# A change to a kernel

A Trainium2 kernel in raw Bass. Each change is traced through the code before it is run; then its result is given, and at the end why.

## The inputs

From the reference program:

~~~python
kernel_name = 'mk_conv_attn_hybrid_d4_conv_nhwc256_r4_23a715'
~~~

The reference program's inputs, by name, type and shape:

~~~text
x: float32 [4, 16, 16, 64]
L0_conv_wq: float32 [64, 8]
L0_conv_bq: float32 [8]
L0_conv_wk: float32 [64, 8]
L0_conv_bk: float32 [8]
L0_conv_wv: float32 [64, 64]
L0_conv_bv: float32 [64]
L0_conv_wo: float32 [64, 64]
L0_conv_bo: float32 [64]
L1_conv_wq: float32 [64, 64]
L1_conv_bq: float32 [64]
L1_conv_wk: float32 [64, 64]
L1_conv_bk: float32 [64]
L1_conv_wv: float32 [64, 64]
L1_conv_bv: float32 [64]
L1_conv_rpb: float32 [8, 13, 13]
L2_ffn_Wr: float32 [64, 8]
L2_ffn_br: float32 [8]
L2_ffn_W1: float32 [8, 64, 128]
L2_ffn_b1: float32 [8, 128]
L2_ffn_W2: float32 [8, 128, 64]
L2_ffn_b2: float32 [8, 64]
L2_ffn_gamma: float32 [64]
L2_ffn_beta: float32 [64]
L3_attn_att_w: float32 [192]
L3_attn_z_w: float32 [64, 128]
L3_attn_z_b: float32 [64]
L3_attn_r_w: float32 [64, 128]
L3_attn_r_b: float32 [64]
L3_attn_f_w: float32 [64, 128]
L3_attn_f_b: float32 [64]
L3_ffn_gate_w: float32 [64, 8]
L3_ffn_gate_b: float32 [8]
L3_ffn_w1: float32 [8, 64, 256]
L3_ffn_b1: float32 [8, 256]
L3_ffn_w2: float32 [8, 256, 64]
L3_ffn_b2: float32 [8, 64]
~~~

## The kernel

This version passes the check below. Parts that the changes do not touch are left out, as marked.

~~~python
from contextlib import ExitStack
import numpy as np
import concourse.bass as bass
from concourse import mybir
P = 128
B, HW, C = 4, 16, 64
N = HW * HW
TB = N // P
T = B * TB
C1 = C + 1
D0 = C // 8
NH, HD, WIN = 8, 8, 7
SPAN = (P // HW + WIN // 2) * HW
OFF = (0, N - SPAN)
NT = 9
KS = NT * HD
VW = 32
MASKED = -1e30
WARM = {"start": 9, "weights": 2, "stacks": 8, "b_norm": 12, "logits": 2, "loads": 4, "routing": 10,
# ... lines 20 to 23 left out
QUAD = 4
# ... lines 25 to 28 left out
E3, F3 = 8, 256
CAP3 = -(-B * N * 5 // (4 * E3))
SLOTS = E3 * CAP3
HALF = SLOTS // P // 2
LN_EPS = 1e-5
F32, F32R, BF16, I32, U32 = (mybir.dt.float32, mybir.dt.float32r, mybir.dt.bfloat16,
# ... lines 35 to 37 left out
AX = mybir.AxisListType
def window_start(i):
    return min(max(i - WIN // 2, 0), HW - WIN)
def columns(*pairs):
    at, where = 0, {}
    for name, width in pairs:
# ... lines 44 to 50 stand in the diff
                   ("gate", E3), ("fb2", E3))
def hybrid_kernel(nc, x, xt, w8, w0, wa, w3, w2a, w2b, cst, bias_q, bias_k, lnw, out):
    ctx = ExitStack()
    with ctx:
        def sb(name, shape, dt=F32):
            return ctx.enter_context(nc.sbuf_tensor(name, shape, dt))
        sems = {}
        def sem(name):
            if name not in sems:
# ... lines 60 to 67 stand in the diff
        identb = sb("identb", [P, P], BF16)
        onesb = sb("onesb", [P, P], BF16)
        bias_mem = sb("bias_mem", [P, 2 * NH * TB * SPAN])
        mid_mem = sb("mid_mem", [P, 7232 + (2 * QUAD - 3) * TB * SPAN])
        half_mem = sb("half_mem", [P, 4992])
        stack_mem = sb("stack_mem", [P, B * NH * N])
        taken = {}
        def view(mem, *shape):
            at = taken.get(id(mem), 0)
            size = int(np.prod(shape[1:]))
            taken[id(mem)] = at + size
            v = mem[0:shape[0], at:at + size]
            if len(shape) == 3:
                return v.rearrange("p (a b) -> p a b", a=shape[1])
            return v.rearrange("p (a b c) -> p a b c", a=shape[1], b=shape[2]) if len(shape) == 4 else v
        def view16(mem, *shape):
            at = taken.get(id(mem), 0)
# ... lines 85 to 96 left out
        mhalf = sb("mhalf", [P, T])
        ident = Cs[:, CST["ident"]]
        X = sb("X", [P, T, C])
        VX = sb("VX", [P, T, C1])
        XT = sb("XT", [C1, B * N])
        A0 = sb("A0", [C1, C1])
        Wvo = sb("Wvo", [C1, C])
        G0 = sb("G0", [C1, B * N])
        S_P = sb("S_P", [P, B, TB, N])
        S_PT = sb("S_PT", [P, B, TB, N])
        nmax = sb("nmax", [P, T])
# ... lines 108 to 121 stand in the diff
        QS, KSt = [stack_mem[0:KS, k * words:(k + 1) * words].bitcast(BF16)
                   .rearrange("r (b h n) -> r b h n", b=B, h=NH) for k in range(2)]
        V1 = view(mid_mem, P, T, NH, VW)
        nm1 = sb("nm1", [P, B, NH, TB], BF16)
        diag1 = view16(half_mem, P, 2, NH, TB * P)
        U1 = view(mid_mem, P, 3, TB * SPAN)
        P1 = view(mid_mem, P, 2 * QUAD, TB * SPAN)
        CT1 = view(mid_mem, P, 2, 512)
        rz1 = sb("rz1", [P, 2, TB * 2, 4])
        ctx1 = sb("ctx1", [P, 2, TB * 2, 4, HD])
# ... lines 132 to 134 left out
        LN_STEPS = [("a", TB * b, TB) for b in range(B)] + \
# ... lines 136 to 209 left out
        SB = view(bias_mem, P, T * P)
        ZT = XHL[:, :, :, :].rearrange("p t k c -> p (t k c)")
        y3 = view(mid_mem, P, T, C)
        sat3 = view(mid_mem, P, T, C)
        nan3 = view(mid_mem, P, T, C)
        wild3 = view(mid_mem, P, T, C)
        Y6 = view(mid_mem, P, T, C)
# ... lines 217 to 219 left out
        def normed(engine, s, b):
            half = b // (B // 2)
            if (s, half) in ON_ACT:
                engine.wait_ge(sem("xn_act"), B // 2 * ON_ACT.index((s, half)) + b % (B // 2) + 1)
# ... lines 224 to 252 stand in the diff
            for b in range(0, B, 2):
                sp.wait_ge(sem("y6"), b + 2)
                for k in range(2):
                    sp.dma_start(o_t[b + k], Y6[:, TB * (b + k):TB * (b + k) + TB, :]) \
                        .then_inc(sem("out_stored"), 16)
            sp.wait_ge(sem("out_stored"), 16 * B)
        @block.sync
        def _(sp):
            sp.dma_start(XT[:, :], xt).then_inc(sem("xt_landed"), 16)
            sp.dma_start(Cs[:, :], cst).then_inc(sem("cst_landed"), 16)
            sp.dma_start(X[:, :, :], x.rearrange("b (q p) c -> p (b q) c", p=P)).then_inc(sem("x_landed"), 16)
# ... lines 264 to 277 stand in the diff
            sp.dma_start(W3s[:, :, :], w3).then_inc(sem("w3_landed"), 16)
            sp.dma_start(W2B[:, :, :, :], w2b).then_inc(sem("w2b_landed"), 16)
            final(sp)
        @block.gpsimd
# ... lines 282 to 287 stand in the diff
                pool.memset(tile, value).then_inc(sem("pool_const"), 1)
            pool.wait_ge(sem("cst_landed"), 16)
# ... lines 290 to 309 stand in the diff
                    (mean2[C:C1, :], 1.0), (ones4[:, :], 1.0), (loads1[:, :], float(N))]):
                if k:
                    pool.wait_ge(sem("later_const"), k)
                pool.memset(tile, value).then_inc(sem("later_const"), 1)
            pool.tensor_copy(prefixb[:, :], Cs[:, CST["prefix"]]).then_inc(sem("later_const"), 1)
            def rstd(s, half=0):
# ... lines 316 to 318 left out
                pool.tensor_tensor(ln_rs[s][:, t], ln_ve[s][:, t], mhalf[:, t], ALU.pow).then_inc(sem("ln_rs"), 1)
                if (s, half) in ON_ACT:
                    pool.wait_ge(sem("ln_rs"), n + 1)
                    pool.wait_ge(sem("ln_nm"), ON_ACT.index((s, half)) + 1)
                    pool.tensor_tensor(ln_nb[s][:, t], ln_nm[s][:, t], ln_rs[s][:, t], ALU.mult) \
# ... lines 324 to 353 left out
            pool.tensor_tensor(SD[:, :, :], ident.unsqueeze(1).to_broadcast([P, T, P]),
                               sid[:, :].unsqueeze(2).to_broadcast([P, T, P]), ALU.mult).then_inc(sem("sd"), 1)
            for h in range(2):
                t = slice(h * T // 2, (h + 1) * T // 2)
                pool.wait_ge(sem("y3"), h + 1)
                pool.tensor_tensor(Y6[:, t, :], y3[:, t, :], X5[:, t, :], ALU.add).then_inc(sem("sum3"), 1)
        @block.tensor
        def _(pe):
            def keep_warm(n, idle):
                for _ in range(n):
                    pe.matmul(idle[:, :].rearrange("p (k q) -> p k q", k=4), onesb[:, :],
                              onesb[:, :].unsqueeze(1).to_broadcast([P, 4, P]), start=True, stop=True)
# ... lines 366 to 374 left out
            def scores(b, lhs, rhs):
                for q in range(TB):
                    last = pe.matmul(bank[4 + b % 2][:, q * N:q * N + N], lhs[:, b * N + q * P:b * N + q * P + P],
                                     rhs[:, b * N:b * N + N], start=True, stop=True)
                return last
            def transpose_p(b):
                for k in range(TB):
                    for q in range(TB):
                        last = pe.transpose(bank[6 + b % 2][:, k * N + q * P:k * N + q * P + P],
                                            S_P[:, b, q, k * P:k * P + P], ident)
                return last
            def attend(b, values, width):
                for k in range(TB):
                    last = pe.matmul(bank[2 + b % 2][0:width, 0:N], values[:, TB * b + k, 0:width],
                                     S_PT[:, b, k, :], start=(k == 0), stop=(k == TB - 1))
                return last
            pe.wait_ge(sem("xt_landed"), 16)
            pe.wait_ge(sem("scaled"), 1)
# ... lines 393 to 463 stand in the diff
                    dst = bank[n % 2][:, q * SPAN:q * SPAN + SPAN]
                    pe.matmul(dst, QS[:, b, h, q * P:q * P + P], KSt[:, b, h, OFF[q]:OFF[q] + SPAN],
                              start=True, stop=False)
                    last = pe.matmul(dst, identb[:, :], biasQb[:, h, q * SPAN:q * SPAN + SPAN],
# ... lines 468 to 491 left out
            def attend1(quad):
                b, half = divmod(quad, NH // QUAD)
                pe.wait_ge(sem("p1"), QUAD * (quad + 1))
                if quad == 0:
                    pe.wait_ge(sem("v1"), 1)
# ... lines 497 to 535 left out
            def self_attention_c(lhs, hand_on, warm, middle):
                for i in range(B + 5):
                    keep_warm(warm.get(i, 0), bank[7])
                    if 0 <= i - 2 < B:
# ... lines 540 to 543 left out
                        scores(b, lhs, XF["c"]).then_inc(sem("att_s"), 1)
# ... lines 545 to 556 left out
                    if 0 <= i - 4 < B:
# ... lines 558 to 561 left out
                        attend(b, XN["c"], C1).then_inc(sem("att_ct_p"), 1)
# ... lines 563 to 575 left out
            for i in range(B + 2):
# ... lines 577 to 585 left out
                if 0 <= i - 1 < B:
# ... lines 587 to 592 left out
                    scores(b, XF["a"], XF["a"]).then_inc(sem("a_s"), 1)
# ... lines 594 to 706 left out
            def turn_y(half):
                if half == 0:
                    pe.wait_ge(sem("sb"), 2)
                pe.wait_ge(sem("yt"), E3 // 2 * (half + 1))
# ... lines 711 to 718 left out
                    pe.wait_ge(sem("sb"), 2)
# ... lines 720 to 772 left out
        def _(act):
            act.dma_start(W8[:, :], w8).then_inc(sem("w8_landed"), 16)
            act.dma_start(W0s[:, :], w0).then_inc(sem("w0_landed"), 16)
            act.wait_ge(sem("a0"), 1)
# ... lines 777 to 810 stand in the diff
                    if n >= 2 * QUAD and n % QUAD == 0:
                        act.wait_ge(sem("av1"), n // QUAD - 1)
                    if h in PE_HEADS:
                        act.wait_ge(sem("s1"), n + 1)
                        act.activation(P1[:, n % (2 * QUAD), :], bank[2 + n % 2][:, 0:TB * SPAN], ACT.Exp) \
                            .then_inc(sem("p1"), 1)
                    else:
                        act.wait_ge(sem("u1"), by_dve(n) + 1)
                        act.activation(P1[:, n % (2 * QUAD), :], U1[:, n % 3, :], ACT.Exp).then_inc(sem("p1"), 1)
                m = n - LAG - 1
                if m >= 0 and m % NH == NH - 1:
# ... lines 822 to 825 left out
                    act.activation(CT1[:, b % 2, :], bank[4 + b % 2][:, :], ACT.Copy).then_inc(sem("ct1"), 1)
            def apply_act(s, src, half):
                act.wait_ge(sem("ln_nb"), ON_ACT.index((s, half)) + 1)
                for t in range(half * T // 2, (half + 1) * T // 2):
                    last = act.activation(XN[s][:, t, 0:C], src[:, t, :], ACT.Identity,
                                          bias=ln_nb[s][:, t:t + 1], scale=ln_rs[s][:, t:t + 1])
                    if t % TB == TB - 1:
                        last.then_inc(sem("xn_act"), 1)
            def attention_act_c(nm, dn, ct, width):
                for i in range(B + 6):
# ... lines 836 to 844 left out
                    if 0 <= i - 2 < B:
                        b = i - 2
                        act.wait_ge(sem("att_nm"), b + 1)
                        for q in range(TB):
                            t = TB * b + q
                            act.activation(S_P[:, b, q, :], bank[4 + b % 2][:, q * N:q * N + N], ACT.Exp,
                                           bias=nm[:, t:t + 1], scale=1.0,
# ... lines 852 to 865 left out
            for i in range(B + 1):
# ... lines 867 to 870 left out
                if i >= 1:
                    b = i - 1
                    act.wait_ge(sem("a_s"), b + 1)
                    act.activation(S_PT[:, b, :, :].rearrange("p k q -> p (k q)"), bank[4 + b % 2][:, :], ACT.Exp,
                                   scale=float(C) ** -0.5).then_inc(sem("a_exp"), 1)
# ... lines 876 to 889 left out
            act.wait_ge(sem("pool_const"), 3)
            act.activation(table[:, :], mhalf[0:1, 0:1], ACT.Gelu).then_inc(sem("table"), 1)
# ... lines 892 to 895 left out
            for i in range(0, B * TOPK, TOPK):
                e = act.value_load(slot_e[0:1, i:i + 1], min_val=0, max_val=E2 - 1)
                act.activation(W1sel[:, i, :], WAs[:, bass.ds(e * F2, F2)], ACT.Copy).then_inc(sem("sel_a"), 1)
# ... lines 899 to 909 left out
            for b in range(B):
                act.wait_ge(sem("d_xf_p"), b + 1)
                act.activation(XF["d"][0:C, b * N:b * N + N], bank[b][0:C, 0:N], ACT.Copy).then_inc(sem("d_xf"), 1)
# ... lines 913 to 917 left out
            act.activation(ex3[:, :, :], d3[:, :, :], ACT.Exp).then_inc(sem("ex3"), 1)
            act.wait_ge(sem("sb_p"), 1)
            for h in range(2):
                act.activation(SB[:, h * 512:h * 512 + 512], bank[6 + h][:, :], ACT.Copy).then_inc(sem("sb"), 1)
            act.wait_ge(sem("gathered"), T)
            for c, at, width in ((0, 0, 512), (2, 1024, 256)):
                act.activation(XB[:, at:at + width], bank[c][:, 0:width], ACT.Copy).then_inc(sem("xb"), 1)
# ... lines 925 to 929 left out
            for e in range(E3 + 1):
                if e < E3:
# ... lines 932 to 934 left out
                    act.activation(H3[:, e % 3, 0, :], UP3[0][e % 2][:, 0:CAP3], ACT.Relu,
                                   bias=Cs[:, CST["fb1"]][:, 2 * e:2 * e + 1]).then_inc(sem("h3"), 1)
                if e == 5:
                    y_high(0)
                if e >= 1:
                    f = e - 1
                    act.wait_ge(sem("down3"), f + 1)
                    act.activation(YT[:, f * CAP3:f * CAP3 + CAP3], bank[f % 2][0:C, 0:CAP3], ACT.Identity,
                                   bias=WAs[0:C, WA["fb2"]][:, f:f + 1]).then_inc(sem("yt"), 1)
            y_high(1)
            act.wait_ge(sem("scattered"), SLOTS // P)
            act.activation(ZT[:, 0:512], bank[6][:, :], ACT.Copy).then_inc(sem("zt"), 1)
            for h in range(2):
                t = slice(h * T // 2, (h + 1) * T // 2)
                act.wait_ge(sem("y3"), h + 1)
                act.activation(wild3[:, t, :], y3[:, t, :], ACT.Abs, scale=0.0).then_inc(sem("wild3"), 1)
        @block.vector
        def _(dve):
            steps = [0]
            def counted(ins):
                steps[0] += 1
                ins.then_inc(sem("vector_step"), 1)
                return steps[0]
            def then(ins):
                dve.wait_ge(sem("vector_step"), counted(ins))
            dve.memset(onesb[:, :], 1.0).then_inc(sem("onesb"), 1)
            dve.wait_ge(sem("onesb"), 1)
# ... lines 962 to 1027 stand in the diff
                                  bank[n % 2][:, 0:TB * SPAN].rearrange("p (q k) -> p q k", q=TB),
                                  AX.X, ALU.max, negate=True).then_inc(sem("nm1"), 1)
            def biased(n):
                dve.wait_ge(sem("s1"), n + 1)
                if n == 0:
# ... lines 1033 to 1035 left out
                dve.tensor_tensor(U1[:, n % 3, :], bank[2 + n % 2][:, 0:TB * SPAN], biasK[:, n % NH, :], ALU.add) \
                    .then_inc(sem("u1"), 1)
            def finish1_reciprocal(b):
                dve.wait_ge(sem("turn1"), b + 1)
                v = bank[6][:, :].rearrange("p (j g w) -> p j g w", j=2 * TB, g=4)
                counted(dve.reciprocal(rz1[:, b % 2, :, :], v[:, :, :, HD]))
            def finish1_divide(b):
                v = bank[6][:, :].rearrange("p (j g w) -> p j g w", j=2 * TB, g=4)
                dve.wait_ge(sem("vector_step"), steps[0])
# ... lines 1045 to 1053 left out
            def blocks_of(s, k):
                n = LN_STEPS.index((s, k * T // 2, T // 2) if s != "a" else (s, TB * k, TB))
                first, blocks = LN_STEPS[n][1:]
# ... lines 1057 to 1062 left out
            def aggregate(s, k):
                blocks, n = blocks_of(s, k)
                t = slice(blocks[0], blocks[-1] + 1)
                dve.wait_ge(sem("vector_step"), steps[0])
# ... lines 1067 to 1070 left out
                dve.tensor_scalar(ln_ve[s][:, t], ln_mv[s][:, t, 1], LN_EPS, None, ALU.add).then_inc(sem("ln_ve"), 1)
# ... lines 1072 to 1074 left out
            def stats(s, src, ready, count, k):
# ... lines 1076 to 1111 left out
            def maxima_c(b):
                dve.wait_ge(sem("att_s"), b + 1)
                t = slice(TB * b, TB * b + TB)
                rows = bank[4 + b % 2][:, :].rearrange("p (q k) -> p q k", q=TB)
                dve.tensor_reduce(nmaxc[:, t], rows, AX.X, ALU.max, negate=True).then_inc(sem("att_nm"), 1)
# ... lines 1117 to 1138 left out
            dve.tensor_scalar(mean2[0:C, :], msum[:, :], 1.0 / N, None, ALU.mult).then_inc(sem("mean2"), 1)
            dve.wait_ge(sem("r_logits"), 1)
            dve.tensor_reduce(col[:, 0:1], bank[4][0:B, 0:E2], AX.X, ALU.max, negate=True).then_inc(sem("r_nm"), 1)
            dve.wait_ge(sem("r_exp"), 1)
            then(dve.reciprocal(col[:, 2:3], col[:, 1:2]))
            dve.tensor_scalar(lg[:, 1, :], lg[:, 0, :], col[:, 2:3], None, ALU.mult).then_inc(sem("r_rw"), 1)
# ... lines 1145 to 1149 left out
            dve.tensor_reduce(col[:, 3:4], lg[:, 3, :], AX.X, ALU.max, negate=True).then_inc(sem("r_nm"), 1)
# ... lines 1151 to 1154 left out
            dve.tensor_scalar(col[:, 6:7], lg[:, 6, 0:1], -1.0, None, ALU.mult).then_inc(sem("r_nm"), 1)
            then(dve.max_index(top_i[:, :], lg[:, 6, :], lg[:, 5, :]))
            id4 = ident[0:B, 0:B].unsqueeze(2).to_broadcast([B, B, TOPK])
            dve.tensor_tensor(spread[:, 1, :, :], top_i[:, 0:TOPK].unsqueeze(1).to_broadcast([B, B, TOPK]), id4,
                              ALU.mult).then_inc(sem("r_spread"), 1)
# ... lines 1160 to 1162 left out
            dve.tensor_tensor(spread[:, 0, :, :], lg[:, 7, 4:4 + TOPK].unsqueeze(1).to_broadcast([B, B, TOPK]), id4,
                              ALU.mult).then_inc(sem("r_spread"), 1)
# ... lines 1165 to 1185 left out
            for i in range(B + 1):
# ... lines 1187 to 1193 left out
                if i >= 1:
                    b = i - 1
                    dve.wait_ge(sem("u_turned"), b + 1)
                    dve.tensor_tensor(U[:, TB * b:TB * b + TB, :],
                                      bank[6 + b % 2][:, 0:TB * C].rearrange("p (q c) -> p q c", q=TB),
                                      XN["b"][:, TB * b:TB * b + TB, 0:C], ALU.add).then_inc(sem("u"), 1)
                if i == B - 1:
                    stats("u", U, "u", B // 2, 0)
            def x4_of(half):
# ... lines 1203 to 1209 left out
                dve.tensor_tensor(X4[:, t, :], un[:, t, :], X3b[:, t, :], ALU.add).then_inc(sem("x4"), 1)
# ... lines 1211 to 1217 left out
            def x5_of(b):
# ... lines 1219 to 1225 left out
                dve.scalar_tensor_tensor(out=X5[:, t, :], in0=gs[:, t, :], scalar=0.5, in1=X4[:, t, :],
                                         op0=ALU.mult, op1=ALU.add).then_inc(sem("x5"), 1)
# ... lines 1228 to 1248 left out
            rows = bank[4][:, 0:T * E3].rearrange("p (t e) -> p t e", t=T)
# ... lines 1250 to 1252 left out
            dve.tensor_tensor(d3[:, :, :], rows, per_expert(mx3[:, :]), ALU.subtract).then_inc(sem("d3"), 1)
            dve.wait_ge(sem("d3"), 1)
            rev = Cs[:, CST["rev"]].rearrange("p (t e) -> p t e", t=T)
            first = Cs[:, CST["first"]].rearrange("p (t e) -> p t e", t=T)
# ... lines 1257 to 1266 left out
            dve.tensor_copy(twice[:, :], Cs[:, CST["twice"]]).then_inc(sem("xl"), 1)
# ... lines 1268 to 1271 left out
            dve.scalar_tensor_tensor(out=sid[:, :], in0=number[:, :], scalar=float(CAP3), in1=sid[:, :],
                                     op0=ALU.is_le, op1=ALU.mult).then_inc(sem("sid"), 1)
# ... lines 1274 to 1287 left out
            dve.wait_ge(sem("sb"), 2)
# ... lines 1289 to 1294 left out
            def y_low(half):
                j = slice(half * HALF, (half + 1) * HALF)
                dve.wait_ge(sem("yh"), half + 1)
                dve.tensor_tensor(YHL[:, j, 1, :], TURN_Y[half][:, 0:HALF * C].rearrange("p (j c) -> p j c", j=HALF),
                                  YHL[:, j, 0, :].bitcast(F32), ALU.subtract).then_inc(sem("yl"), 1)
            for e in range(E3):
# ... lines 1301 to 1303 left out
                dve.tensor_scalar(H3[:, e % 3, 1, :], UP3[1][e % 2][:, 0:CAP3],
                                  Cs[:, CST["fb1"]][:, 2 * e + 1:2 * e + 2], 0.0, ALU.add, ALU.max).then_inc(sem("h3_v"), 1)
# ... lines 1306 to 1317 left out
            for h, t in enumerate(halves):
                dve.wait_ge(sem("z_turned"), h + 1)
                dve.tensor_tensor(y3[:, t, :], bank[h][:, 0:T // 2 * C].rearrange("p (q c) -> p q c", q=T // 2),
                                  gate3[:, t].unsqueeze(2).to_broadcast([P, T // 2, C]), ALU.mult).then_inc(sem("y3"), 1)
            for h, t in enumerate(halves):
                dve.wait_ge(sem("y3"), h + 1)
                then(dve.tensor_tensor(nan3[:, t, :], y3[:, t, :], y3[:, t, :], ALU.is_equal))
                then(dve.scalar_tensor_tensor(out=sat3[:, t, :], in0=y3[:, t, :], scalar=1e4, in1=nan3[:, t, :],
                                              op0=ALU.min, op1=ALU.mult))
                then(dve.scalar_tensor_tensor(out=sat3[:, t, :], in0=sat3[:, t, :], scalar=-1e4, in1=X5[:, t, :],
                                              op0=ALU.max, op1=ALU.add))
# ... lines 1329 to 1331 left out
def pack(pairs, where, rows, width):
    a = np.zeros((rows, width), np.float32)
    for name, value in pairs.items():
        a[:value.shape[0], where[name]] = value
# ... lines 1336 to 1343 stand in the diff
    start = np.array([window_start(i) for i in range(HW)])
    n = np.arange(N)
    i, j = n // HW, n % HW
    ok = (i[None] >= start[i][:, None]) & (i[None] < start[i][:, None] + WIN) & \
         (j[None] >= start[j][:, None]) & (j[None] < start[j][:, None] + WIN)
    full = np.full((NH, N, N), MASKED, np.float32)
    qi, ki = np.nonzero(ok)
# ... lines 1351 to 1353 left out
        k[:, :, s, :] = full[:, OFF[s]:OFF[s] + SPAN, s * P:s * P + P].transpose(2, 0, 1)
    return q.reshape(P, NH, TB * SPAN), k.reshape(P, NH, TB * SPAN)
def kernel(**inputs):
    import concourse.bacc as bacc
# ... lines 1358 to 1370 stand in the diff
        "fb1": a["L3_ffn_b1"].reshape(E3, 2, P).transpose(2, 0, 1).reshape(P, E3 * 2),
        "twice": np.tile(np.eye(C, dtype=np.float32), (2, 1)),
        "slot": (1 + p[:, None] + P * np.arange(10)[None]).astype(np.float32),
    }, CST, P, CST_W)
    w8 = np.concatenate([with_bias(a["L0_conv_wq"], a["L0_conv_bq"]).T,
                         with_bias(a["L0_conv_wk"], a["L0_conv_bk"]).T], 1)
    wvT = np.zeros((C1, C1), np.float32)
    wvT[:C] = with_bias(a["L0_conv_wv"], a["L0_conv_bv"]).T
# ... lines 1379 to 1386 stand in the diff
    att = a["L3_attn_att_w"]
    y3 = np.zeros((C1, C1), np.float32)
    y3[np.arange(C), np.arange(C)] = att[2 * C:]
    y3[C, :C] = att[C:2 * C]
    y3[:C, C] = att[:C]
    gw = np.concatenate([a["L3_attn_z_w"], a["L3_attn_r_w"], a["L3_attn_f_w"]], 0)
    gbias = np.concatenate([a["L3_attn_z_b"], a["L3_attn_r_b"], a["L3_attn_f_b"]])
    wa = pack({
        "w1": np.concatenate([a["L2_ffn_W1"].transpose(1, 0, 2).reshape(C, E2 * F2),
                              a["L2_ffn_b1"].reshape(1, E2 * F2)]),
        "wr": with_bias(a["L2_ffn_Wr"], a["L2_ffn_br"]),
        "b2": a["L2_ffn_b2"].T,
        "y3": y3,
        "gx": with_bias(gw[:, :C].T, gbias),
# ... lines 1401 to 1404 left out
    arrays = {
        "x": a["x"].reshape(B, N, C), "xt": with_bias(a["x"].reshape(B * N, C).T, np.ones(B * N, np.float32)), "w8": w8, "w0": w0, "wa": wa,
        "w3": np.tile(a["L3_ffn_w1"].transpose(1, 0, 2), (2, 1, 1)),
# ... lines 1408 to 1419 left out
~~~

## The check

Each version is built for the chip and then run in the instruction-level simulator with its race detector on. The run must end, and the outputs must be finite and agree with the reference within bounds. A version can fail by a data race, a semaphore race, a deadlock, NaN or inf, wrong values, a read of memory that it has not written, or a refusal by the build. The simulator fills memory that was never written with NaN and refuses most reads of bytes that still belong to an earlier tile.

## Change 1, to the kernel above

~~~diff
--- before.py
+++ after.py
@@ -44,7 +44,7 @@
         where[name] = slice(at, at + width)
         at += width
     return where, at
-CST, CST_W = columns(("ident", P), ("prefix", P), ("pair", C), ("rev", T * E3),
+CST, CST_W = columns(("ident", P), ("prefix", P), ("pair", C), ("unpair", C), ("rev", T * E3),
                      ("first", T * E3), ("slot", 10), ("expert", T * E3), ("fb1", E3 * 2), ("twice", C))
 W0, W0_W = columns(("wvT", C1), ("wo", C), ("wqk1", 2 * C), ("wv1", C))
 WA, WA_W = columns(("w1", E2 * F2), ("wr", E2), ("b2", E2), ("y3", C1), ("gx", 3 * C), ("ga", 3 * C),
@@ -60,8 +60,7 @@
                 sems[name] = ctx.enter_context(nc.semaphore(name))
             return sems[name]
         bank = [ctx.enter_context(nc.psum_tensor(f"bank{i}", [P, 512], F32)) for i in range(8)]
-        q_parts = nc.dram_tensor("q_parts", (B, 3, C, N), BF16, kind="Internal").ap()
-        k_parts = nc.dram_tensor("k_parts", (B, 5, C, N), BF16, kind="Internal").ap()
+        qk_parts = nc.dram_tensor("qk_parts", (B, 5, 2 * C, N), BF16, kind="Internal").ap()
         W8 = sb("W8", [D0, 2 * C1])
         W0s = sb("W0s", [C1, W0_W])
         Cs = sb("Cs", [P, CST_W])
@@ -108,14 +107,13 @@
         rden = sb("rden", [P, T])
         X1 = sb("X1", [P, T, C])
         gn_st = sb("gn_st", [C, B, 6])
-        gn_mv = sb("gn_mv", [C, B, 3])
+        gn_mv = sb("gn_mv", [C, B, 2])
+        gn_e = sb("gn_e", [C1, B, 2])
         gn_g = sb("gn_g", [C, B, 3])
         gn_v = sb("gn_v", [C, B])
-        gn_sq = sb("gn_sq", [C, B])
         gn_r = sb("gn_r", [C, B])
         gn_nb = sb("gn_nb", [C, B])
         XN1 = sb("XN1", [C1, B * N])
-        QK = view(mid_mem, P, B * N)
         qkr = view(mid_mem, P, B * N)
         part = view16(half_mem, P, 3, B * N)
         words = B * NH * N // 2
@@ -224,29 +222,22 @@
             else:
                 others = sum((s, h) in ON_ACT for h in range(half))
                 engine.wait_ge(sem(s + "_xn"), b + 1 - B // 2 * others)
+        QK_BANK = (4, 6, 5, 2)
         UP3 = ((bank[3], bank[4]), (bank[5], bank[2]))
         TURN_Y = (bank[6], bank[3])
         block = ctx.enter_context(nc.Block())
         o_t = out.rearrange("b (q p) c -> b p q c", p=P)
-        def store(queue, b, target, source, parts):
-            queue.wait_ge(sem("qk_part"), 3 * b + parts)
-            queue.dma_start(target.rearrange("i r n -> r i n"), source[:, 0:parts, b * N:b * N + N]) \
+        def store_parts(queue, b, parts, at):
+            queue.wait_ge(sem("qk_part"), 2 * b + parts - 1)
+            queue.dma_start(qk_parts[b, at:at + parts].rearrange("i r n -> r i n"), part[:, 0:parts, b * N:b * N + N]) \
                 .then_inc(sem(f"parts_stored{b}"), 16)
-        def store_queries(queue, b):
-            store(queue, b, q_parts[b], part[0:C], 3)
-        def store_keys(queue, b):
-            store(queue, b, k_parts[b, 0:3], part[C:2 * C], 3)
-        def store_repeated(queue, b):
-            store(queue, b, k_parts[b, 3:5], part[C:2 * C], 2)
         def load_stack(queue, b, pieces):
-            queue.wait_ge(sem(f"parts_stored{b}"), 3 * 16)
-            for piece in pieces:
-                if piece == "queries":
-                    rows = q_parts[b].rearrange("i (d h) n -> (i d) (h n)", h=NH)
-                    stack, rows = QS, rows.unsqueeze(0).to_broadcast([3, 3 * HD, NH * N])
-                else:
-                    rows = k_parts[b, piece:piece + 3].rearrange("i (d h) n -> (i d) (h n)", h=NH)
-                    stack = KSt[3 * HD * piece:3 * HD * piece + 3 * HD]
+            queue.wait_ge(sem(f"parts_stored{b}"), 2 * 16)
+            for kind, piece in pieces:
+                side, stack = (0, QS) if kind == "queries" else (1, KSt)
+                first = 0 if kind == "queries" else piece
+                stack = stack[3 * HD * piece:3 * HD * piece + 3 * HD]
+                rows = qk_parts[b, first:first + 3].rearrange("i (d s h) n -> s (i d) (h n)", d=HD, s=2)[side]
                 queue.dma_start(stack[:, b, :, :].rearrange("r h n -> r (h n)"), rows) \
                     .then_inc(sem(f"stack_landed{b}"), 16)
         def final(sp):
@@ -264,14 +255,13 @@
             sp.dma_start(biasQ[:, :, :], bias_q).then_inc(sem("biasQ_landed"), 16)
             sp.dma_start(biasK[:, :, :], bias_k).then_inc(sem("biasK_landed"), 16)
             sp.dma_start(WAs[:, :], wa).then_inc(sem("wa_landed"), 16)
-            store_repeated(sp, 0)
-            store_queries(sp, 0)
-            load_stack(sp, 0, ("queries", 1))
+            store_parts(sp, 0, 2, 3)
+            store_parts(sp, 0, 3, 0)
+            load_stack(sp, 0, [("keys", 1), ("queries", 0), ("queries", 1)])
             for b in range(1, B):
-                store_repeated(sp, b)
-                store_queries(sp, b)
-                store_keys(sp, b)
-                load_stack(sp, b, ("queries", 0, 1, 2))
+                store_parts(sp, b, 2, 3)
+                store_parts(sp, b, 3, 0)
+                load_stack(sp, b, [(kind, piece) for piece in range(3) for kind in ("queries", "keys")])
             sp.wait_ge(sem("x2_done"), B)
             sp.dma_start(W2A[:, :, :], w2a).then_inc(sem("w2a_landed"), 16)
             sp.dma_start(gb[:, :, :], lnw.unsqueeze(0).to_broadcast([P, 2, C])).then_inc(sem("gb_landed"), 16)
@@ -282,6 +272,7 @@
         def _(pool):
             for k, (tile, value) in enumerate([
                     (VX[:, :, C:C1], 1.0), (XN1[C:C1, :], 1.0), (mhalf[:, :], -0.5),
+                    (gn_e[C:C1, :, 0], 0.0), (gn_e[C:C1, :, 1], LN_EPS),
                     (V1[:, :, :, HD:VW], 0.0), (V1[:, :, :, HD:HD + 1], 1.0)]):
                 if k:
                     pool.wait_ge(sem("pool_const"), k)
@@ -290,20 +281,26 @@
             pool.tensor_copy(identb[:, :], ident).then_inc(sem("pool_const"), 1)
             pool.wait_ge(sem("biasQ_landed"), 16)
             pool.tensor_copy(biasQb[:, :, :], biasQ[:, :, :]).then_inc(sem("pool_const"), 1)
+            def group_rstd(b):
+                pool.wait_ge(sem("gn_v"), b + 1)
+                pool.tensor_tensor(gn_r[:, b:b + 1], gn_v[:, b:b + 1], mhalf[0:C, 0:1], ALU.pow) \
+                    .then_inc(sem("gn_rstd"), 1)
+            group_rstd(0)
             pool.wait_ge(sem("biasK_landed"), 16)
-            pool.wait_ge(sem("pool_const"), 7)
+            pool.wait_ge(sem("pool_const"), 9)
             some_heads = slice(PE_HEADS[0], NH, PE_HEADS[1] - PE_HEADS[0])
             pool.tensor_copy(bias_part[:, 0, :, :], biasK[:, some_heads, :]).then_inc(sem("bias_part"), 1)
             pool.wait_ge(sem("bias_part"), 1)
             pool.tensor_tensor(bias_rest[:, :, :], biasK[:, some_heads, :], bias_part[:, 0, :, :], ALU.subtract) \
                 .then_inc(sem("bias_part"), 1)
-            pool.wait_ge(sem("gn_step"), 2)
-            pool.tensor_tensor(gn_r[:, :], gn_v[:, :], mhalf[0:C, 0:B], ALU.pow).then_inc(sem("gn_rstd"), 1)
+            group_rstd(1)
             pool.wait_ge(sem("bias_part"), 2)
             pool.tensor_copy(bias_part[:, 1, :, :], bias_rest[:, :, :]).then_inc(sem("bias_part"), 1)
+            group_rstd(2)
             pool.wait_ge(sem("bias_part"), 3)
             pool.tensor_tensor(bias_part[:, 2, :, :], bias_rest[:, :, :], bias_part[:, 1, :, :], ALU.subtract) \
                 .then_inc(sem("bias_part"), 1)
+            group_rstd(3)
             for k, (tile, value) in enumerate([
                     (XN["a"][:, :, C:C1], 1.0), (XN["c"][:, :, C:C1], 1.0), (XF["a"][C:C1, :], 1.0),
                     (XF["b"][C:C1, :], 1.0),
@@ -393,71 +390,99 @@
             for b in range(B):
                 pe.matmul(bank[b][0:C1, 0:N], A0[:, :], XT[:, b * N:b * N + N], start=True, stop=True) \
                     .then_inc(sem("g0_p"), 1)
-            for i in range(B + 2):
-                if i < B:
-                    pe.wait_ge(sem("g0"), i + 1)
-                    if i >= 2:
-                        pe.wait_ge(sem("exp0"), 2 * (i - 1))
-                    scores(i, G0, XT).then_inc(sem("s0"), 1)
-                if i == 1:
-                    pe.wait_ge(sem("wvo_s"), 1)
-                    for t in range(T):
-                        last = pe.matmul(bank[7][:, t * C:t * C + C], XT[:, t * P:t * P + P], Wvo[:, :],
-                                         start=True, stop=True)
-                    last.then_inc(sem("vx_p"), 1)
-                if 0 <= i - 1 < B:
-                    b = i - 1
-                    pe.wait_ge(sem("exp0"), 2 * b + 2)
-                    if b == 0:
-                        pe.wait_ge(sem("cst_landed"), 16)
-                    if b == 1:
-                        pe.wait_ge(sem("vx"), 1)
-                    if b >= 2:
-                        pe.wait_ge(sem("pt0"), b - 1)
-                    transpose_p(b).then_inc(sem("pt0_p"), 1)
-                if 0 <= i - 2 < B:
-                    b = i - 2
-                    pe.wait_ge(sem("pt0"), b + 1)
-                    if b == 0:
-                        pe.wait_ge(sem("pool_const"), 1)
-                        pe.wait_ge(sem("vx"), 1)
-                    if b < 2:
-                        pe.wait_ge(sem("g0"), b + 3)
-                    else:
-                        pe.wait_ge(sem("x1"), b - 1)
-                    for q in range(TB):
-                        for k in range(TB):
-                            last = pe.matmul(bank[2 + b % 2][:, q * C1:q * C1 + C1], S_PT[:, b, k, q * P:q * P + P],
-                                             VX[:, TB * b + k, :], start=(k == 0), stop=(k == TB - 1))
-                    last.then_inc(sem("o0"), 1)
-            for b in range(B):
+            def scores0(b):
+                pe.wait_ge(sem("g0"), b + 1)
+                if b >= 2:
+                    pe.wait_ge(sem("exp0"), 2 * (b - 1))
+                scores(b, G0, XT).then_inc(sem("s0"), 1)
+            def values0():
+                pe.wait_ge(sem("wvo_s"), 1)
+                for t in range(T):
+                    last = pe.matmul(bank[7][:, t * C:t * C + C], XT[:, t * P:t * P + P], Wvo[:, :],
+                                     start=True, stop=True)
+                last.then_inc(sem("vx_p"), 1)
+            def turn_p0(b):
+                pe.wait_ge(sem("exp0"), 2 * b + 2)
+                if b == 0:
+                    pe.wait_ge(sem("cst_landed"), 16)
+                if b == 1:
+                    pe.wait_ge(sem("vx"), 1)
+                if b >= 2:
+                    pe.wait_ge(sem("pt0"), b - 1)
+                transpose_p(b).then_inc(sem("pt0_p"), 1)
+            def attend0(b):
+                pe.wait_ge(sem("pt0"), b + 1)
+                if b == 0:
+                    pe.wait_ge(sem("pool_const"), 1)
+                    pe.wait_ge(sem("vx"), 1)
+                if b < 2:
+                    pe.wait_ge(sem("g0"), b + 3)
+                else:
+                    pe.wait_ge(sem("x1"), b - 1)
+                for q in range(TB):
+                    for k in range(TB):
+                        last = pe.matmul(bank[2 + b % 2][:, q * C1:q * C1 + C1], S_PT[:, b, k, q * P:q * P + P],
+                                         VX[:, TB * b + k, :], start=(k == 0), stop=(k == TB - 1))
+                last.then_inc(sem("o0"), 1)
+            def turn_x1(b):
                 pe.wait_ge(sem("x1"), b + 1)
                 for q in range(TB):
-                    last = pe.transpose(bank[4 + b][0:C, q * P:q * P + P], X1[:, TB * b + q, :], ident)
+                    last = pe.transpose(bank[b % 2][0:C, q * P:q * P + P], X1[:, TB * b + q, :], ident)
                 last.then_inc(sem("x1t_p"), 1)
-            pe.wait_ge(sem("gn_step"), 1)
-            pe.matmul(bank[0][0:C, 0:3 * B], Cs[0:C, CST["pair"]], gn_mv[:, :, :].rearrange("c b k -> c (b k)"),
-                      start=True, stop=True).then_inc(sem("gn_pair"), 1)
-            for b in range(B):
-                pe.wait_ge(sem("xn1_a" if b % 2 else "xn1"), b // 2 + 1)
+            def pair(b):
+                pe.wait_ge(sem("gn_e"), b + 1)
                 if b == 0:
                     pe.wait_ge(sem("pool_const"), 5)
+                pe.matmul(bank[b % 2][0:C, N:N + 2], Cs[0:C1, CST["pair"]], gn_e[:, b, :], start=True, stop=True)
+                pe.matmul(bank[b % 2][0:C, N + 2:N + 3], Cs[0:C, CST["unpair"]], gn_e[0:C, b, 0:1],
+                          start=True, stop=True).then_inc(sem("gn_pair"), 1)
+            def project(b):
+                pe.wait_ge(sem("xn1"), b + 1)
+                if b == 0:
+                    pe.wait_ge(sem("pool_const"), 7)
                     pe.wait_ge(sem("scaled"), 2)
-                pe.matmul(bank[b][:, 0:N], W0s[:, W0["wqk1"]], XN1[:, b * N:b * N + N], start=True, stop=True) \
-                    .then_inc(sem("qk_p"), 1)
+                if b == 2:
+                    pe.wait_ge(sem("exp0"), 2 * B)
+                pe.matmul(bank[QK_BANK[b]][:, 0:N], W0s[:, W0["wqk1"]], XN1[:, b * N:b * N + N],
+                          start=True, stop=True).then_inc(sem("qk_p"), 1)
+            scores0(0)
+            values0()
+            turn_p0(0)
+            scores0(1)
+            attend0(0)
+            scores0(2)
+            turn_x1(0)
+            turn_p0(1)
+            scores0(3)
+            pair(0)
+            turn_p0(2)
+            attend0(1)
+            project(0)
+            turn_x1(1)
+            attend0(2)
+            turn_p0(3)
+            pair(1)
+            turn_x1(2)
+            attend0(3)
+            project(1)
+            pair(2)
+            turn_x1(3)
+            project(2)
+            pair(3)
+            project(3)
             for t in range(T):
-                last = pe.matmul(bank[4][:, t * C:t * C + C], XN1[:, t * P:t * P + P], W0s[:, W0["wv1"]],
+                last = pe.matmul(bank[7][:, t * C:t * C + C], XN1[:, t * P:t * P + P], W0s[:, W0["wv1"]],
                                  start=True, stop=True)
             last.then_inc(sem("v1_p"), 1)
             def max_scores(b, h):
                 n = b * NH + h
                 if n == 0:
-                    keep_warm(WARM["stacks"], bank[7])
+                    keep_warm(WARM["stacks"], bank[0])
                 if h == 0:
-                    pe.wait_ge(sem(f"stack_landed{b}"), 4 * 16)
+                    pe.wait_ge(sem(f"stack_landed{b}"), 6 * 16)
                     if b == 0:
-                        pe.wait_ge(sem("pool_const"), 7)
-                        pe.wait_ge(sem("qkf"), B - 1)
+                        pe.wait_ge(sem("pool_const"), 9)
+                        pe.wait_ge(sem("qk_rest"), B)
                 if n >= 2:
                     pe.wait_ge(sem("nm1"), n - 1)
                 for q in range(TB):
@@ -777,34 +802,52 @@
             act.activation(A0[:, :], bank[6][0:C1, 0:C1], ACT.Copy, scale=float(D0) ** -0.5) \
                 .then_inc(sem("scaled"), 1)
             act.wait_ge(sem("w0_landed"), 16)
-            wq = W0s[:, W0["wqk1"].start:W0["wqk1"].start + C]
+            wq = W0s[:, W0["wqk1"]].rearrange("c (d s h) -> c d s h", d=HD, s=2)[:, :, 0, :]
             act.activation(wq, wq, ACT.Copy, scale=float(HD) ** -0.5).then_inc(sem("scaled"), 1)
             for b in range(B):
                 act.wait_ge(sem("g0_p"), b + 1)
                 act.activation(G0[:, b * N:b * N + N], bank[b][0:C1, 0:N], ACT.Copy).then_inc(sem("g0"), 1)
-            for i in range(B):
-                if i == 1:
-                    act.wait_ge(sem("vx_p"), 1)
-                    act.activation(VX[:, :, 0:C], bank[7][:, :].rearrange("p (t c) -> p t c", t=T), ACT.Copy) \
-                        .then_inc(sem("vx"), 1)
-                act.wait_ge(sem("nm0"), i + 1)
+            def exp0(b):
+                act.wait_ge(sem("nm0"), b + 1)
                 for q in range(TB):
-                    t = TB * i + q
-                    act.activation(S_P[:, i, q, :], bank[4 + i % 2][:, q * N:q * N + N], ACT.Exp,
+                    t = TB * b + q
+                    act.activation(S_P[:, b, q, :], bank[4 + b % 2][:, q * N:q * N + N], ACT.Exp,
                                    bias=nmax[:, t:t + 1]).then_inc(sem("exp0"), 1)
-            act.wait_ge(sem("gn_step"), 3)
-            act.wait_ge(sem("gn_rstd"), 1)
-            for b in (1, 3):
-                act.activation(XN1[0:C, b * N:b * N + N], bank[4 + b][0:C, 0:N], ACT.Identity,
-                               bias=gn_nb[:, b:b + 1], scale=gn_r[:, b:b + 1]).then_inc(sem("xn1_a"), 1)
-            for b in range(1, B):
+            def turned_p0(b):
+                act.wait_ge(sem("pt0_p"), b + 1)
+                act.activation(S_PT[:, b, :, :].rearrange("p k q -> p (k q)"), bank[6 + b % 2][:, :], ACT.Copy) \
+                    .then_inc(sem("pt0"), 1)
+            def normed0(b):
+                act.wait_ge(sem("gn_nb"), b + 1)
+                act.activation(XN1[0:C, b * N:b * N + N], bank[b % 2][0:C, 0:N], ACT.Identity,
+                               bias=gn_nb[:, b:b + 1], scale=gn_r[:, b:b + 1]).then_inc(sem("xn1"), 1)
+            def high_part(b):
                 act.wait_ge(sem("qk_p"), b + 1)
-                act.activation(QK[:, b * N:b * N + N], bank[b][:, 0:N], ACT.Copy).then_inc(sem("qkf"), 1)
-            store_keys(act, 0)
-            load_stack(act, 0, (0, 2))
+                act.activation(part[:, 0, b * N:b * N + N], bank[QK_BANK[b]][:, 0:N], ACT.Copy) \
+                    .then_inc(sem("part_high"), 1)
+            exp0(0)
+            act.wait_ge(sem("vx_p"), 1)
+            act.activation(VX[:, :, 0:C], bank[7][:, :].rearrange("p (t c) -> p t c", t=T), ACT.Copy) \
+                .then_inc(sem("vx"), 1)
+            turned_p0(0)
+            exp0(1)
+            exp0(2)
+            turned_p0(1)
+            turned_p0(2)
+            normed0(0)
+            exp0(3)
+            high_part(0)
+            turned_p0(3)
+            normed0(1)
+            high_part(1)
+            normed0(2)
+            high_part(2)
+            load_stack(act, 0, [("keys", 0), ("keys", 2), ("queries", 2)])
+            normed0(3)
+            high_part(3)
             act.wait_ge(sem("v1_p"), 1)
             act.activation(V1[:, :, :, 0:HD],
-                           bank[4][:, :].rearrange("p (t h d) -> p t h d", t=T, h=NH), ACT.Copy).then_inc(sem("v1"), 1)
+                           bank[7][:, :].rearrange("p (t h d) -> p t h d", t=T, h=NH), ACT.Copy).then_inc(sem("v1"), 1)
             for n in range(B * NH + LAG + 2):
                 b, h = divmod(n, NH)
                 if b < B:
@@ -962,66 +1005,71 @@
             dve.tensor_copy(onesf[:, :], onesb[:, :]).then_inc(sem("onesb"), 1)
             dve.wait_ge(sem("wvo"), 1)
             dve.tensor_copy(Wvo[:, :], bank[7][0:C1, 0:C]).then_inc(sem("wvo_s"), 1)
-            for i in range(B + 2):
-                if i < B:
-                    dve.wait_ge(sem("s0"), i + 1)
-                    dve.tensor_reduce(nmax[:, TB * i:TB * i + TB],
-                                      bank[4 + i % 2][:, :].rearrange("p (q k) -> p q k", q=TB),
-                                      AX.X, ALU.max, negate=True).then_inc(sem("nm0"), 1)
-                if 0 <= i - 1 < B:
-                    b = i - 1
-                    dve.wait_ge(sem("pt0_p"), b + 1)
-                    dve.tensor_copy(S_PT[:, b, :, :].rearrange("p k q -> p (k q)"), bank[6 + b % 2][:, :]) \
-                        .then_inc(sem("pt0"), 1)
-                if 0 <= i - 2 < B:
-                    b = i - 2
-                    v = bank[2 + b % 2][:, 0:TB * C1].rearrange("p (q c) -> p q c", q=TB)
-                    dve.wait_ge(sem("o0"), b + 1)
-                    then(dve.reciprocal(rden[:, TB * b:TB * b + TB], v[:, :, C]))
-                    if b == 0:
-                        dve.wait_ge(sem("x_landed"), 16)
-                    for q in range(TB):
-                        t = TB * b + q
-                        last = dve.scalar_tensor_tensor(
-                            out=X1[:, t, :], in0=v[:, q, 0:C], scalar=rden[:, t:t + 1],
-                            in1=X[:, t, :], op0=ALU.mult, op1=ALU.add)
-                    last.then_inc(sem("x1"), 1)
-            stats = []
-            for b in range(B):
+            def maximum0(b):
+                dve.wait_ge(sem("s0"), b + 1)
+                dve.tensor_reduce(nmax[:, TB * b:TB * b + TB], bank[4 + b % 2][:, :].rearrange("p (q k) -> p q k", q=TB),
+                                  AX.X, ALU.max, negate=True).then_inc(sem("nm0"), 1)
+            def update0(b):
+                v = bank[2 + b % 2][:, 0:TB * C1].rearrange("p (q c) -> p q c", q=TB)
+                dve.wait_ge(sem("o0"), b + 1)
+                then(dve.reciprocal(rden[:, TB * b:TB * b + TB], v[:, :, C]))
+                if b == 0:
+                    dve.wait_ge(sem("x_landed"), 16)
+                for q in range(TB):
+                    t = TB * b + q
+                    last = dve.scalar_tensor_tensor(
+                        out=X1[:, t, :], in0=v[:, q, 0:C], scalar=rden[:, t:t + 1],
+                        in1=X[:, t, :], op0=ALU.mult, op1=ALU.add)
+                last.then_inc(sem("x1"), 1)
+            def group_moments(b):
                 dve.wait_ge(sem("x1t_p"), b + 1)
-                stats.append(counted(dve.bn_stats(gn_st[:, b, :], bank[4 + b][0:C, 0:N])))
-            for b in range(B):
-                dve.wait_ge(sem("vector_step"), stats[b])
-                last = counted(dve.bn_aggr(gn_mv[:, b, 0:2], gn_st[:, b, :]))
-            dve.wait_ge(sem("vector_step"), last)
-            dve.tensor_tensor(gn_mv[:, :, 2], gn_mv[:, :, 0], gn_mv[:, :, 0], ALU.mult).then_inc(sem("gn_step"), 1)
-            dve.wait_ge(sem("gn_pair"), 1)
-            then(dve.tensor_copy(gn_g[:, :, :].rearrange("c b k -> c (b k)"), bank[0][0:C, 0:3 * B]))
-            then(dve.tensor_tensor(gn_sq[:, :], gn_g[:, :, 0], gn_g[:, :, 0], ALU.mult))
-            then(dve.scalar_tensor_tensor(out=gn_v[:, :], in0=gn_g[:, :, 1], scalar=LN_EPS, in1=gn_g[:, :, 2],
-                                          op0=ALU.add, op1=ALU.add))
-            dve.tensor_tensor(gn_v[:, :], gn_v[:, :], gn_sq[:, :], ALU.subtract).then_inc(sem("gn_step"), 1)
-            dve.wait_ge(sem("gn_rstd"), 1)
-            dve.scalar_tensor_tensor(out=gn_nb[:, :], in0=gn_g[:, :, 0], scalar=-1.0, in1=gn_r[:, :],
-                                     op0=ALU.mult, op1=ALU.mult).then_inc(sem("gn_step"), 1)
-            dve.wait_ge(sem("gn_step"), 3)
-            for b in (0, 2):
-                dve.tensor_scalar(XN1[0:C, b * N:b * N + N], bank[4 + b][0:C, 0:N], gn_r[:, b:b + 1],
-                                  gn_nb[:, b:b + 1], ALU.mult, ALU.add).then_inc(sem("xn1"), 1)
-            for b in range(B):
+                then(dve.bn_stats(gn_st[:, b, :], bank[b % 2][0:C, 0:N]))
+                then(dve.bn_aggr(gn_mv[:, b, :], gn_st[:, b, :]))
+                counted(dve.tensor_copy(gn_e[0:C, b, 0:1], gn_mv[:, b, 0:1]))
+                dve.scalar_tensor_tensor(out=gn_e[0:C, b, 1:2], in0=gn_mv[:, b, 0:1], scalar=gn_mv[:, b, 0:1],
+                                         in1=gn_mv[:, b, 1:2], op0=ALU.mult, op1=ALU.add).then_inc(sem("gn_e"), 1)
+            def group_variance(b):
+                dve.wait_ge(sem("gn_pair"), b + 1)
+                then(dve.tensor_copy(gn_g[:, b, :], bank[b % 2][0:C, N:N + 3]))
+                dve.scalar_tensor_tensor(out=gn_v[:, b:b + 1], in0=gn_g[:, b, 0:1], scalar=gn_g[:, b, 2:3],
+                                         in1=gn_g[:, b, 1:2], op0=ALU.mult, op1=ALU.add).then_inc(sem("gn_v"), 1)
+            def group_offset(b):
+                dve.wait_ge(sem("gn_rstd"), b + 1)
+                dve.tensor_tensor(gn_nb[:, b:b + 1], gn_g[:, b, 2:3], gn_r[:, b:b + 1], ALU.mult) \
+                    .then_inc(sem("gn_nb"), 1)
+            def lower_parts(b):
                 c = slice(b * N, b * N + N)
-                if b == 0:
-                    dve.wait_ge(sem("qk_p"), 1)
-                    whole = bank[0][:, 0:N]
-                else:
-                    dve.wait_ge(sem("qkf"), b)
-                    whole = QK[:, c]
-                dve.tensor_copy(part[:, 0, c], whole).then_inc(sem("qk_part"), 1)
-                dve.wait_ge(sem("qk_part"), 3 * b + 1)
-                then(dve.tensor_tensor(qkr[:, c], whole, part[:, 0, c], ALU.subtract))
+                dve.wait_ge(sem("part_high"), b + 1)
+                dve.tensor_tensor(qkr[:, c], bank[QK_BANK[b]][:, 0:N], part[:, 0, c], ALU.subtract) \
+                    .then_inc(sem("qk_rest"), 1)
+                dve.wait_ge(sem("qk_rest"), b + 1)
                 dve.tensor_copy(part[:, 1, c], qkr[:, c]).then_inc(sem("qk_part"), 1)
-                dve.wait_ge(sem("qk_part"), 3 * b + 2)
+                dve.wait_ge(sem("qk_part"), 2 * b + 1)
                 dve.tensor_tensor(part[:, 2, c], qkr[:, c], part[:, 1, c], ALU.subtract).then_inc(sem("qk_part"), 1)
+            maximum0(0)
+            maximum0(1)
+            update0(0)
+            maximum0(2)
+            group_moments(0)
+            group_variance(0)
+            maximum0(3)
+            group_offset(0)
+            update0(1)
+            lower_parts(0)
+            group_moments(1)
+            update0(2)
+            group_variance(1)
+            group_offset(1)
+            group_moments(2)
+            update0(3)
+            lower_parts(1)
+            group_variance(2)
+            group_offset(2)
+            group_moments(3)
+            lower_parts(2)
+            group_variance(3)
+            group_offset(3)
+            lower_parts(3)
             def maxima(n):
                 dve.wait_ge(sem("mx1"), n + 1)
                 dve.tensor_reduce(nm1[:, n // NH, n % NH, :],
@@ -1336,8 +1384,9 @@
     return a
 def with_bias(w, b):
     return np.concatenate([w, b[None, :]], 0)
-def feature_head(w):
-    return w.reshape(*w.shape[:-1], NH, HD).swapaxes(-1, -2).reshape(w.shape)
+def feature_side_head(wq, wk):
+    both = [w.reshape(-1, NH, HD).swapaxes(1, 2) for w in (wq, wk)]
+    return np.stack(both, 2).reshape(-1, 2 * NH * HD)
 def bias_tables(rpb):
     q = np.full((P, NH, TB, SPAN), MASKED, np.float32)
     k = np.full((P, NH, TB, SPAN), MASKED, np.float32)
@@ -1358,13 +1407,15 @@
     from concourse.bass_utils import run_bass_kernel_spmd
     a = {k: np.ascontiguousarray(np.asarray(v)) for k, v in inputs.items()}
     p = np.arange(P)
-    pair = np.zeros((C, C), np.float32)
+    pair = np.zeros((C1, C), np.float32)
     for c in range(C):
         pair[c, c // 2 * 2:c // 2 * 2 + 2] = 0.5
+    pair[C] = 1.0
     cst = pack({
         "ident": np.eye(P, dtype=np.float32),
         "prefix": (p[:, None] <= p[None]).astype(np.float32),
         "pair": pair,
+        "unpair": -pair,
         "rev": np.tile(np.arange(E3, 0, -1, dtype=np.float32), (P, T)),
         "first": np.tile(np.arange(E3, dtype=np.float32) * CAP3, (P, T)),
         "expert": np.tile(np.arange(E3, dtype=np.float32), (P, T)),
@@ -1379,8 +1430,8 @@
     wvT[C, C] = 1.0
     w0 = pack({
         "wvT": wvT, "wo": with_bias(a["L0_conv_wo"], a["L0_conv_bo"]),
-        "wqk1": with_bias(np.concatenate([feature_head(a["L1_conv_wq"].T), feature_head(a["L1_conv_wk"].T)], 1),
-                          np.concatenate([feature_head(a["L1_conv_bq"]), feature_head(a["L1_conv_bk"])])),
+        "wqk1": feature_side_head(with_bias(a["L1_conv_wq"].T, a["L1_conv_bq"]),
+                                  with_bias(a["L1_conv_wk"].T, a["L1_conv_bk"])),
         "wv1": with_bias(a["L1_conv_wv"].T, a["L1_conv_bv"]),
     }, W0, C1, W0_W)
     bias_q, bias_k = bias_tables(a["L1_conv_rpb"])
~~~

### Trace

1. The diff, in order.
 - CST gains "unpair" (64 columns).
 - One DRAM tensor `qk_parts` (B, 5, 2C, N) replaces two.
 - `gn_mv` narrows; `gn_e` [65, 4, 2] is new; `gn_sq` and `QK` go.
 - `QK_BANK = (4, 6, 5, 2)`; `store_parts` and `load_stack` are rewritten; SP's store and load calls change.
 - Pool: two more memsets, and `group_rstd` per batch.
 - PE: layer 0 is flattened into a hand-written order; x1 turns use banks 0 and 1; V1 moves to bank 7; warm matmuls use bank 0.
 - ACT and DVE: matching orders; semaphores part_high, qk_rest, gn_e, gn_v, gn_nb.
 - Host: `feature_side_head`, `pair` with 65 rows, `unpair`.

2. Pool counts. The memsets are VX 1, XN1 2, mhalf 3, gn_e 4 and 5, V1 6 and 7; identb makes 8, biasQb 9. `pair(0)` waits 5, `project(0)` 7, `max_scores` 9. ACT's Gelu wait of 3 still covers mhalf, and `attend0(0)` waits 1 for VX. All counts agree.

3. PSUM on PE, call by call.
 - `scores0(2)` in bank 4 waits exp0 >= 2. ACT's exp0 waited for nm0, so the DVE read is covered too. `scores0(3)` in bank 5 waits 4.
 - `turn_x1(0)` writes bank 0. G0's copies of banks 0 to 2 were waited by `attend0(0)` (g0 >= 3). `attend0(1)` waits g0 >= 4 before bank 3, and bank 1 is free for `turn_x1(1)`.
 - `project(0)` writes bank 4. Its last readers are maximum0(2) and exp0(2); `turn_p0(2)` waited exp0 >= 6.
 - `attend0(2)` in bank 2 waits x1 >= 1; `attend0(3)` in bank 3 waits 2.
 - `project(1)` in bank 6: turned_p0(2) is covered by pt0 >= 4 in `attend0(3)`.
 - `project(2)` in bank 5 waits exp0 >= 8.
 - `project(3)` in bank 2 needs update0(2), and `turn_x1(3)` waited x1 >= 4.

4. Can `turn_x1(2)` overwrite bank 0 while ACT's `normed0(0)` reads it? It waits only x1 >= 3 itself, but `project(0)` earlier on PE waited xn1 >= 1, and that increment follows the read. Bank 1 for `turn_x1(3)` has `project(1)` with xn1 >= 2. `group_variance` reads precede gn_v, gn_rstd, gn_nb and xn1. That overwrite is ordered.

5. `pair(b)` writes columns 256 to 258 of the bank holding the x1 turn. `start=True` clears has_written bits and not data, per the Trainium skill's PSUM page, so columns 0:256 survive for normed0. bn_stats finished before gn_e rose, since `then(...)` waits it out; no DVE read overlaps the PE write.

6. V1 matmuls in bank 7: turn_p0(3) was read by turned_p0(3), with pt0 >= 4 waited. Warm matmuls now write bank 0, whose last reader normed0(2) precedes xn1 >= 3. Had they stayed in bank 7 they would have hit V1. The first max_scores waits qk_rest >= 4, which frees banks 4, 6, 5 and 2. `attend1` waits v1.

7. Deadlock hunt.
 - DVE: maximum0(0), (1), update0(0) (o0 1: pt0 1, from ACT's third item), maximum0(2), moments(0) (turn_x1(0) needs x1 1), variance(0).
 - `pair(0)` sits behind `turn_p0(1)` (exp0 4, from nm0 2) and `scores0(3)`, both reachable. maximum0(3) follows; offset(0) needs Pool, which waits gn_v 1 from variance(0), its own pool_const counts and DMAs already issued.
 - ACT normed0(0) gets gn_nb 1, exp0(3) nm0 4, high_part(0) qk_p 1.
 - Middle: update0(1) needs o0 2, from pt0 2. lower_parts(0) needs part_high 1. moments(1) needs x1t_p 2, from x1 2. update0(2) needs o0 3, from pt0 3. `turn_p0(3)` needs exp0 8, then `pair(1)` gn_e 2. offset(1) needs Pool's second rstd, after biasK.
 - moments(2): x1t_p 3 from x1 3. update0(3): o0 4 needs pt0 4, ACT's turned_p0(3), behind only high_part(0). lower_parts(1) needs normed0(1), project(1), high_part(1).
 - End: pair(2), turn_x1(3) with x1 4, normed0(2), project(2), high_part(2). ACT's `load_stack` waits 32 from SP's two stores, which need qk_part 1 and 2, already raised. Then moments(3), pair(3), offset(3), normed0(3), project(3), lower_parts(3). No cycle.

8. Stores. For parts 2 the wait is 2b+1, for parts 3 it is 2b+2. DVE raises qk_part to 2b+1 after part 1 and 2b+2 after part 2. part 0 is written by ACT, and DVE waited part_high before raising either. Each batch's own semaphore reaches 32, the full count of both DMAs. stack_landed0 gets 3 from SP and 3 from ACT, 96; later batches get 6 from SP.

9. Load addresses. `"i (d s h) n -> s (i d) (h n)"`: d stride is 16*256 = 4096, times 8 is 32768, equal to the i stride 128*256. So (i d) merges, and (h n) is 2048 contiguous elements. Key pieces read slots p..p+2 of (0,1,2,0,1); queries always 0..2. Each fills 24 rows, 72 in all. Host columns are (HD, 2, NH), matching d s h; ACT scales s = 0 through the same split, bias row included.

10. Group norm values. gn_e column 1 is mean² + var, row 64 is 0 and eps, and pair row 64 is 1. gn_g is mean, E+eps, -mean. gn_v = mean*(-mean)+E+eps, the former variance plus eps. gn_nb = -mean*r. `unpair` uses rows 0:64 only. The unwaited tensor_copy into gn_e column 0 precedes the increment-carrying instruction on strict-FIFO VectorE, and the two write different columns.

11. DVE same-engine reads: bn_stats, bn_aggr, gn_g, qkr and part 1 each have a wait before use. gn_r reaches ACT through gn_rstd and gn_nb. The new DVE forms take one PSUM tensor at most; gn_e memset starts at partition 64; Pool touches SBUF only.

12. Space: Cs grows 256 bytes and the small tiles barely; mid_mem now holds 1024+2048+1056+2816+1024 = 7968 of 8992 words. V1, U1, P1 and CT1 move down 1024 words. Later views over the same memory stand in omitted lines, so that aliasing cannot be checked; no printed line shows an overlap.

13. Weighing: every printed bank reuse, count and address closes. The riskiest new access is `turn_x1(2)` over bank 0 against normed0(0), closed by `pe.wait_ge(sem("xn1"), b + 1)` in `project(0)`. The remaining doubt is the shifted mid_mem views. The forecast is a pass.

Verdict before the run: it passes the check (chance of passing: 84 in 100).

### Result

The version passed the check. It also gave the right result on a Trainium2 chip.

## Why change 1 passed

A near version failed with a data race:

~~~text
PsumBankConflict: PSUM bank conflict (core 0): PE WRITE(bank3) and the earlier DVE READ(bank3) both use PSUM bank 3, partitions 0-31, and nothing orders them: the earlier instruction is DVE instruction #14 and engine PE is only synchronized with DVE instructions through #13.
Prior Instruction I-1973 : DVE TensorCopy wait:S[gn_pair]>=1 out=[dt.float32@gn_g_set:[[12, 64], [1, 3]]] in=[dt.float32@bank3_set+256:[[512, 64], [1, 3]]]  update:S[vector_step]++1
[cut]
~~~

From that version to this one (the hunks that bear on the fault; 6 others are left out):

~~~diff
--- before.py
+++ after.py
@@ -435,7 +434,6 @@
                 if b == 0:
                     pe.wait_ge(sem("pool_const"), 5)
-                at = N + 4 * b
-                pe.matmul(bank[3][0:C, at:at + 2], Cs[0:C1, CST["pair"]], gn_e[:, b, :], start=True, stop=True)
-                pe.matmul(bank[3][0:C, at + 2:at + 3], Cs[0:C, CST["unpair"]], gn_e[0:C, b, 0:1],
+                pe.matmul(bank[b % 2][0:C, N:N + 2], Cs[0:C1, CST["pair"]], gn_e[:, b, :], start=True, stop=True)
+                pe.matmul(bank[b % 2][0:C, N + 2:N + 3], Cs[0:C, CST["unpair"]], gn_e[0:C, b, 0:1],
                           start=True, stop=True).then_inc(sem("gn_pair"), 1)
             def project(b):
@@ -1035,7 +1030,6 @@
                                          in1=gn_mv[:, b, 1:2], op0=ALU.mult, op1=ALU.add).then_inc(sem("gn_e"), 1)
             def group_variance(b):
-                at = N + 4 * b
                 dve.wait_ge(sem("gn_pair"), b + 1)
-                then(dve.tensor_copy(gn_g[:, b, :], bank[3][0:C, at:at + 3]))
+                then(dve.tensor_copy(gn_g[:, b, :], bank[b % 2][0:C, N:N + 3]))
                 dve.scalar_tensor_tensor(out=gn_v[:, b:b + 1], in0=gn_g[:, b, 0:1], scalar=gn_g[:, b, 2:3],
                                          in1=gn_g[:, b, 1:2], op0=ALU.mult, op1=ALU.add).then_inc(sem("gn_v"), 1)
~~~

The easiest break is a PE write into a bank where DVE still reads the pair results. The near version put them in bank 3, `bank[3][0:C, at:at + 2]`, and copied them with `bank[3][0:C, at:at + 3]`.

After `pair(0)` the PE order is `turn_p0(2)`, then `attend0(1)`, which writes `bank[2 + b % 2]`, bank 3. Its waits, pt0 >= 2 and g0 >= 4, come from ACT and say nothing of the copy. PE's knowledge of DVE ends at the gn_e increment awaited by `pair(0)`, which fits "only synchronized with DVE instructions through #13". The message names the reader; the PE writer is likely `attend0(1)`.

Here the results sit in `bank[b % 2]`. The next PE write to bank 0 is `turn_x1(2)`, after `project(0)` has waited `pe.wait_ge(sem("xn1"), b + 1)`. That increment follows gn_nb, which follows gn_rstd, then gn_v, then the copy. For bank 1, `project(1)` stands before `turn_x1(3)` in the same way.

The deciding rule is in the message: two engines' accesses to one bank on the same partitions must be ordered. The Trainium skill's PSUM page agrees, by bank and quadrant, disjoint columns included.

The trace in hindsight. The forecast was right. No step on ordering, counts or addresses proved false, but step 12 was wrong that the later views over mid_mem stand in omitted lines: `y3`, `sat3`, `nan3`, `wild3` and `Y6` are printed as `view(mid_mem, P, T, C)`. Step 4 decided it: it followed the `group_variance` read through gn_v, gn_rstd, gn_nb and xn1 to the PE waits before both `turn_x1(2)` and `turn_x1(3)`. Step 3 covered the reuse of banks 2 and 3 by `attend0`, and step 5 the pair columns beside the turned x1. Recounted: pool_const reaches 9, stack_landed0 reaches 96, and the listed mid_mem views add to 7968 of 8992 words. Those five take 512 words each and would not fit after 7968, so where they start depends on left-out lines; the pass settles that doubt for this version, as do the right values on the chip.

To carry over. When small matmul results are parked in spare columns of a PSUM bank, find the next PE write to any column of that bank on the same partitions, and check that a wait before it follows the other engine's read of those results.
